# A change to a kernel

A Trainium2 kernel in raw Bass. Each change is traced through the code before it is run; then its result is given, and at the end why.

## The inputs

From the reference program:

~~~python
kernel_name = 'mk_vit_tower_d2_tok_img1024_r4_6803d2'
~~~

The reference program's inputs, by name, type and shape:

~~~text
x: float32 [16, 3, 96, 96]
L0_tok_W: float32 [768, 256]
L0_attn_fwd_Wz: float32 [4, 256, 256]
L0_attn_fwd_bz: float32 [4, 256]
L0_attn_fwd_Wh: float32 [4, 256, 256]
L0_attn_fwd_bh: float32 [4, 256]
L0_attn_bwd_Wz: float32 [4, 256, 256]
L0_attn_bwd_bz: float32 [4, 256]
L0_attn_bwd_Wh: float32 [4, 256, 256]
L0_attn_bwd_bh: float32 [4, 256]
L0_attn_fusion_W: float32 [256, 512]
L0_attn_fusion_b: float32 [256]
L0_attn_ln_gamma: float32 [256]
L0_attn_ln_beta: float32 [256]
L0_ffn_gate_w: float32 [8, 256]
L0_ffn_gate_up_proj: float32 [8, 2048, 256]
L0_ffn_down_proj: float32 [8, 256, 1024]
L1_attn_wq: float32 [8, 256, 64]
L1_attn_wk: float32 [8, 256, 64]
L1_attn_wv: float32 [8, 256, 64]
L1_attn_wo: float32 [8, 64, 256]
L1_attn_w_lr: float32 [256, 2]
L1_attn_w_target: float32 [256, 256]
L1_attn_w_gates: float32 [256, 8]
L1_attn_rms_w: float32 [256]
L1_ffn_ln1_g: float32 [256]
L1_ffn_ln1_b: float32 [256]
L1_ffn_w1: float32 [1024, 256]
L1_ffn_b1: float32 [1024]
L1_ffn_ln2_g: float32 [1024]
L1_ffn_ln2_b: float32 [1024]
L1_ffn_w2: float32 [256, 1024]
L1_ffn_b2: float32 [256]
~~~

## The kernel

This version passes the check below. Parts that the changes do not touch are left out, as marked.

~~~python
from contextlib import ExitStack
import concourse.bass as bass
from concourse import mybir
F32 = mybir.dt.float32
F32R = mybir.dt.float32r
ALU = mybir.AluOpType
ACT = mybir.ActivationFunctionType
AX_X = mybir.AxisListType.X
P = 128
B, S = 16, 36
T = B * S
H = 256
KH = H // P
NT = T // 2
TT = 96
JT = NT // TT
FLAT = 768
KF = FLAT // P
L = 4
UNITS = 4
STEPS = L * UNITS
E = 8
I = 1024
KI = I // P
HEADS, DH = 8, 64
AT = 2 * S
NAT = T // AT
EPS = 1e-5
RMS_EPS = 1.1920928955078125e-07
# ... lines 30 to 34 left out
V_BZ, V_BH, V_GAM, V_BET, V_FB, V_RMS = 0, 16, 32, 34, 36, 38
V_L1G, V_L1B, V_B1, V_GB2, V_B2, V_N = 40, 42, 44, 52, 68, 70
LN_IN = 0
LN_GRU = 2
LN_MOE = 18
LN_ATT = 20
LN_MLP = 22
LN_OUT = 24
LN_ALL = 24
def tower(nc, patches, w_tok, w_gru, w_fus, vecs, w_gate, w_up, w_down, w_qkv, w_gates, w_o, w_1, w_2, out):
    with ExitStack() as ctx:
        def sb(name, shape, dt=F32):
            return ctx.enter_context(nc.sbuf_tensor(name, shape, dt))
        def sem(name):
            return ctx.enter_context(nc.semaphore(name))
        bank = ctx.enter_context(nc.psum_tensor("bank", [P, 8, 512], F32))
# ... lines 51 to 53 left out
        wf = sb("wf", [P, 4, H])
        vec = sb("vec", [P, V_N])
# ... lines 56 to 60 left out
        wdn2 = sb("wdn2", [P, 2, KI, H])
        wdn = [wdn2[:, i] for i in range(2)]
        ident = sb("ident", [P, P])
        ones = sb("ones", [P, P])
        identr = sb("identr", [TT, TT], F32R)
# ... lines 66 to 71 stand in the diff
        cmask = sb("cmask", [AT, AT])
        ranks = sb("ranks", [P, E])
        h = sb("h", [P, KH, T])
        xn = sb("xn", [P, KH, T])
        zz = [sb(f"zz{i}", [P, KH, NT]) for i in range(2)]
        aa = [sb(f"aa{i}", [P, KH, NT]) for i in range(2)]
        tt = [sb(f"tt{i}", [P, KH, NT]) for i in range(2)]
        gru_y = sb("gru_y", [P, UNITS, KH, NT])
        gru_x = sb("gru_x", [P, UNITS, KH, NT])
        yy = [gru_y[:, i] for i in range(UNITS)]
        xx = [gru_x[:, i] for i in range(UNITS)]
        sq = [sb(f"sq{i}", [P, KH, NT]) for i in range(2)]
        stat = [sb(f"stat{i}", [TT, 6]) for i in range(2)]
        msq = [sb(f"msq{i}", [TT, 3]) for i in range(2)]
        var = [sb(f"var{i}", [TT, 3]) for i in range(2)]
# ... lines 87 to 92 stand in the diff
        s_in = [sem(f"s_in{k}") for k in range(KF)]
        s_const = sem("s_const")
# ... lines 95 to 100 stand in the diff
        s_stc = sem("s_stc")
        s_ve = sem("s_ve")
        s_pow = sem("s_pow")
        s_rm = sem("s_rm")
        s_bc = sem("s_bc")
        s_norm = sem("s_norm")
        s_aff = sem("s_aff")
# ... lines 108 to 113 stand in the diff
        chain = [0]
        def link(dve, ins):
            chain[0] += 1
            ins.then_inc(s_v, 1)
            dve.wait_ge(s_v, chain[0])
        def bias_column(s):
            l, _, d, _ = unit(s)
            return (l * 2 + d) * 2
        def both(x):
# ... lines 123 to 131 stand in the diff
            if LN_GRU <= i < LN_MOE:
                return yy[(i - LN_GRU) % UNITS]
            return h[:, :, half(i % 2)]
        def ln_target(i):
            if LN_GRU <= i < LN_MOE:
                return yy[(i - LN_GRU) % UNITS]
            return xn[:, :, half(i % 2)]
# ... lines 139 to 149 left out
        before = sb("before", [TT, TT])
# ... lines 151 to 170 left out
        s_rbp = sem("s_rbp"); s_rb = [sem(f"s_rb{n}") for n in range(2)]; s_xtp = sem("s_xtp"); s_xt = sem("s_xt"); s_add = sem("s_add")
# ... lines 172 to 188 left out
        s_ptp = sem("s_ptp"); s_pt = sem("s_pt"); s_o = sem("s_o"); s_oc = sem("s_oc")
# ... lines 190 to 213 left out
        def _(sp):
# ... lines 215 to 218 left out
            for l in range(L):
                sp.dma_start(wg[:, l], w_gru[l].rearrange("d g (k p) n -> p d g k n", p=P)).then_inc(s_load[f"wg{l}"], 16)
            sp.dma_start(wf[:], w_fus.rearrange("(k p) n -> p k n", p=P)).then_inc(s_load["wf"], 16)
            sp.dma_start(wr[:], w_gate.rearrange("(k p) n -> p k n", p=P)).then_inc(s_load["wr"], 16)
            def experts_load(c):
                for i in range(2):
                    sp.dma_start(wup[i][:], w_up[i].rearrange("(k p) n -> p k n", p=P)).then_inc(s_upw[c][i], 16)
                    sp.dma_start(wdn[i], w_down[i].rearrange("(k p) n -> p k n", p=P)).then_inc(s_dnw[c][i], 16)
                    if c == 0 and i == 0:
                        sp.wait_ge(s_tok, 4)
                        sp.dma_start(wqkv, w_qkv.rearrange("(k p) n -> p k n", p=P)).then_inc(s_load["wqkv"], 16)
                        sp.dma_start(wo, w_o.rearrange("(k p) n -> p k n", p=P)).then_inc(s_load["wo"], 16)
                        sp.dma_start(wga[:], w_gates.rearrange("(k p) n -> p k n", p=P)).then_inc(s_load["wga"], 16)
                with sp.Fori(1, NP) as pair:
                    for i in range(2):
                        sp.wait_ge(ps[c]["gu"], pair * 2 * KI + (i - 1) * KI)
                        sp.dma_start(wup[i][:], w_up[pair * 2 + i].rearrange("(k p) n -> p k n", p=P))\
                          .then_inc(s_upw[c][i], 16)
                        sp.wait_ge(ps[c]["dmm"], pair * 2 + (i - 1))
# ... lines 238 to 245 left out
            sp.wait_ge(s_add, 2)
            sp.dma_start(w1, w_1.rearrange("(k p) n -> p k n", p=P)).then_inc(s_load["w1"], 16)
            sp.dma_start(w2, w_2.rearrange("(k p) n -> p k n", p=P)).then_inc(s_load["w2"], 16)
# ... lines 249 to 253 left out
        def _(pool):
            pool.memset(ident[:], 0.0).then_inc(s_const, 1)
# ... lines 256 to 273 left out
            pool.affine_select(out=cmask[:, 0:S], in_=cmask[:, 0:S], compare_op=ALU.is_gt, fill=MASKED, base=S,
                               pattern=[[0, S]], channel_multiplier=-1).then_inc(s_const, 1)
            def power(i):
                pool.wait_ge(s_ve, i + 1)
# ... lines 278 to 317 stand in the diff
                to = sq[i % 2][:, 0, :]
                for m in range(1, KI):
# ... lines 320 to 322 left out
                    pool.tensor_tensor(to, gsq[n][:, 0, :] if m == 1 else to, gsq[n][:, m, :], ALU.add)\
                        .then_inc(s_acc, 1)
# ... lines 325 to 363 stand in the diff
                    for m in range(KH):
                        last = pe.matmul(bank[:, 2 * n + m, 0:NT], wt[:, k, m * P:(m + 1) * P],
                                         xp[:, k, half(n)], start=(k == 0), stop=(k == KF - 1))
# ... lines 367 to 379 stand in the diff
                        last = pe.matmul(bank[:, 2 * n + m, 0:NT], wf[:, k, m * P:(m + 1) * P],
                                         xx[2 * n + k // 2][:, k % 2, :], start=(k == 0), stop=(k == 3))
                last.then_inc(s_fus, 1)
            def products(s, g):
                l, u, d, n = unit(s)
                if g == 0:
                    if l == 0:
                        pe.wait_ge(s_norm, n + 1)
                    else:
                        pe.wait_ge(s_aff, s - UNITS + 1)
                    if u == 0:
                        pe.wait_ge(s_load[f"wg{l}"], 16)
                if s == 0 and g == 1:
                    pe.wait_ge(s_norm, 2)
                if s >= 1:
                    pe.wait_ge((s_gz, s_gt)[g], s)
                for m in range(KH):
                    for k in range(KH):
                        src = xn[:, k, half(n)] if l == 0 else xx[u][:, k, :]
# ... lines 399 to 422 stand in the diff
                for k in range(KH):
                    last = pe.matmul(bank[0:TT, 7, j * E:(j + 1) * E], xn[:, k, j * TT:(j + 1) * TT], wr[:, k, :],
                                     start=(k == 0), stop=(k == KH - 1))
            last.then_inc(s_logit, 1)
            for j in range(6):
                for m in range(KH):
# ... lines 429 to 435 stand in the diff
            pe.matmul(bank[0:TT, 7, 0:6 * E], before[:], flat(msk), start=True, stop=False)
            pe.matmul(bank[0:TT, 7, 0:6 * E], ones[0:TT, 0:TT], flat(pre), start=False, stop=True).then_inc(s_rank, 1)
            stay_warm(22, 4)
            pe.wait_ge(s_xt, 6)
            pe.wait_ge(s_rk, 1)
            for j in range(6):
                last = pe.matmul(bank[0:E, j // JT, j % JT * TT:(j % JT + 1) * TT], rk[:, j, :], identr[:],
# ... lines 443 to 445 left out
            pe.transpose(bank[0:1, 7, 0:TT], rmx[:], ident[0:TT, 0:TT]).then_inc(s_rmt, 1)
# ... lines 447 to 517 left out
            def experts(c):
# ... lines 519 to 539 left out
                stay_warm(5, 4)
                turn_down(c, E - 1)
                stay_warm(14, 4)
                scatter(c, E - 1, 1)
            experts(0)
            pe.wait_ge(s_flag, 1)
# ... lines 546 to 554 stand in the diff
                n, c, m = q // 8, q % 8 // 4, q % 4
                if q % 8 == 0:
                    pe.wait_ge(s_aff, affine_count(LN_ATT + n))
                if q == 2:
                    pe.wait_ge(s_norm, LN_ATT + 2)
# ... lines 560 to 578 left out
            pe.wait_ge(s_vgc, NAT)
            pe.wait_ge(s_ge, NAT)
# ... lines 581 to 602 left out
            def values(t):
                pe.wait_ge(s_pt, t + 1)
                if t >= 2:
                    pe.wait_ge(s_oc, t - 1)
# ... lines 607 to 614 left out
            def project(n):
                pe.wait_ge(s_load["wo"], 16)
                pe.wait_ge(s_oc, (n + 1) * NAT // 2)
# ... lines 618 to 633 left out
            for t in range(NAT):
                if t + 2 < NAT:
                    scores(t + 2)
                else:
                    pe.wait_ge(s_scf, t + 1)
                    stay_warm(7, (0, 5)[t % 2], AT)
                if t >= 1:
                    values(t - 1)
                turn(t)
                if t == NAT - 2:
# ... lines 644 to 658 stand in the diff
                if m == 0:
                    pe.wait_ge(s_xs, n + 1)
                if q >= 2:
                    pe.wait_ge(s_gel, q - 1)
                for k in range(KH):
                    for part in (xh[n], xl[n]):
                        last = pe.matmul(bank[:, m % 2, 0:NT], q1[:, k, m * P:(m + 1) * P], part[:, k, :],
                                         start=(k == 0 and part is xh[n]), stop=(k == KH - 1 and part is xl[n]))
                last.then_inc(s_u, 1)
            def outward(q):
                n, k = q // KI, q % KI
                pe.wait_ge(s_ys, q + 1)
                if q == 0:
                    pe.wait_ge(s_norm, LN_MLP + 2)
                if q == KI:
                    stay_warm(10)
                    pe.wait_ge(s_norm, LN_OUT + 1)
                yh_, yl_ = yh[q % YB], yl[q % YB]
                for m in range(KH):
                    for part in (yh_, yl_):
                        last = pe.matmul(bank[:, 2 + m, 0:NT], q2[:, k, m * P:(m + 1) * P], part,
                                         start=(k == 0 and part is yh_), stop=(k == KI - 1 and part is yl_))
                last.then_inc(s_w2, 1)
            def close(n):
# ... lines 683 to 689 stand in the diff
                    outward(q - 2)
                if q == KI + 1:
                    close(0)
                    stay_warm(14)
                    ln_spread(LN_OUT)
# ... lines 695 to 701 left out
            for n in range(2):
                pe.wait_ge(s_fin, n + 1)
                for j in range(JT):
                    t = n * JT + j
                    if t >= 2:
                        pe.wait_ge(s_trc, t - 1)
                    for m in range(KH):
                        last = pe.transpose(bank[0:TT, t % 2, m * P:(m + 1) * P],
                                            h[:, m, t * TT:(t + 1) * TT], ident[:])
# ... lines 711 to 721 stand in the diff
                    if LN_GRU <= i < LN_MOE:
                        src, dst = yy[(i - LN_GRU) % UNITS][:, m, :], xx[(i - LN_GRU) % UNITS][:, m, :]
                    else:
                        src = dst = xn[:, m, half(i % 2)]
                    last = sc_.activation(dst, src, ACT.Identity, scale=vec[:, gain + m:gain + m + 1],
                                          bias=vec[:, shift + m:shift + m + 1] if shift is not None else 0.0)
                last.then_inc(s_aff, 1)
# ... lines 729 to 762 stand in the diff
            for j in range(6):
                sc_.wait_ge(s_xtp, j + 1)
                sc_.activation(xth[:, j, :], bank[0:TT, TURN_BANKS[j], 0:H], ACT.Copy).then_inc(s_xh, 1)
            def rank_rows():
                for e in range(E):
                    sc_.wait_ge(s_rbp, 2 * e + 1)
                    sc_.activation(rkb[:, e, half(0)], bank[:, 2 * e % 4, 0:NT], ACT.Copy).then_inc(s_rb[0], 1)
# ... lines 770 to 782 left out
            def sigmoids(c, x, i):
                for m in range(KI):
# ... lines 785 to 787 left out
                    sc_.activation(sg[m % 2], bank[:, 4 + m % 2, 0:C], ACT.Sigmoid).then_inc(ps[c]["sig"], 1)
# ... lines 789 to 804 left out
            with sc_.If(sc_.value_load(flag[0:1, 0:1]) > 0):
                for c in range(1, PASSES):
# ... lines 807 to 813 stand in the diff
            sc_.wait_ge(s_load["w2"], 16)
            sc_.activation(qtmp[:, 0, :], w1.rearrange("p k n -> p (k n)"), ACT.Abs,
# ... lines 816 to 818 left out
            for q in range(16):
                n, c, m = q // 8, q % 8 // 4, q % 4
                sc_.wait_ge(s_qk, q + 1)
                sc_.activation((qt, kt)[c][:, m, half(n)], bank[:, q % 4, 0:NT], ACT.Copy,
                               scale=DH ** -0.5 if c == 0 else 1.0).then_inc(s_qkc, 1)
            for t in range(NAT):
                sc_.wait_ge(s_vg, t + 1)
                sc_.activation(gex[:, t, :], bank[0:AT, 2 * (t % 2) + 1, 0:HEADS], ACT.Exp, scale=-1.0).then_inc(s_ge, 1)
                sc_.activation(vt[:, t, :], bank[0:AT, 2 * (t % 2), :], ACT.Copy).then_inc(s_vgc, 1)
            def keep_out(t):
                sc_.wait_ge(s_o, t + 1)
                sc_.activation(ot[:, :, t * AT:(t + 1) * AT],
                               bank[:, (4, 7)[t % 2], 0:4 * AT].rearrange("p (e t) -> p e t", e=4),
                               ACT.Copy).then_inc(s_oc, 1)
            for t in range(NAT + 1):
# ... lines 834 to 836 left out
                if t >= 1:
                    sc_.wait_ge(s_ptp, t)
                    if t >= 3:
                        sc_.wait_ge(s_o, t - 2)
                    sc_.activation(pt[(t - 1) % 2][:].rearrange("p (b e) t -> p b (e t)", b=2),
# ... lines 842 to 850 stand in the diff
            def mean_part(n):
                sc_.wait_ge(s_gb, 1)
                sc_.wait_ge(s_bc, LN_OUT + n + 1)
                for m in range(KH):
                    last = sc_.activation((zz, tt)[n][1][:, m, :], bank[:, 6, 0:NT], ACT.Identity, scale=gb[:, m, 0:1],
                                          bias=gbn[:, m:m + 1])
                last.then_inc(s_mg, 1)
            for n in range(2):
                for m in range(KI):
# ... lines 860 to 863 left out
                    sc_.activation(gy[n][:, m, :], bank[:, m % 2, 0:NT], ACT.Gelu, scale=wsi[:, 0:1],
                                   bias=vec[:, V_B1 + m:V_B1 + m + 1]).then_inc(s_gel, 1)
                    sc_.wait_ge(s_gel, q + 1)
                    sc_.activation(gsq[n][:, m, :], gy[n][:, m, :], ACT.Square).then_inc(s_gsq, 1)
            mean_part(1)
            for t in range(6):
                sc_.wait_ge(s_tr, t + 1)
                sc_.activation(oc[:, t, :], bank[0:TT, t % 2, 0:H], ACT.Copy).then_inc(s_trc, 1)
        @block.vector
        def _(dve):
# ... lines 874 to 910 stand in the diff
            dve.tensor_copy(identr[:], ident[0:TT, 0:TT])
            dve.tensor_copy(identb[:], ident[0:AT, 0:AT])
            dve.tensor_copy(cmask4[:].rearrange("p (e t) -> p e t", e=4),
                            cmask[:].rearrange("p (o t) -> p o t", o=1).broadcast_to([AT, 4, AT])).then_inc(s_vconst, 1)
            for n in range(2):
                for m in range(KH):
# ... lines 917 to 967 stand in the diff
                    last = dve.scalar_tensor_tensor(out=h[:, m, half(n)], in0=bank[:, 2 * n + m, 0:NT],
# ... lines 969 to 975 stand in the diff
            dve.wait_ge(s_logit, 1)
            link(dve, dve.tensor_reduce(mx1[:], lg, AX_X, ALU.max))
            dve.tensor_tensor(pr[:], lg, over(mx1[:]), ALU.subtract).then_inc(s_max, 2)
            dve.wait_ge(s_exp, 1)
            link(dve, dve.tensor_reduce(mx1[:], pr[:], AX_X, ALU.add))
            link(dve, dve.reciprocal(mx1[:], mx1[:]))
            link(dve, dve.tensor_tensor(pr[:], pr[:], over(mx1[:]), ALU.mult))
            dve.wait_ge(s_const, 12)
            prefer = ranks[0:TT, :].rearrange("p (o e) -> p o e", o=1).broadcast_to([TT, 6, E])
            def rows_low(j):
                dve.wait_ge(s_xh, j + 1)
                dve.tensor_tensor(xtl[:, j, :], bank[0:TT, TURN_BANKS[j], 0:H], xth[:, j, :].bitcast(F32),
                                  ALU.subtract).then_inc(s_xt, 1)
            def beside(ins, j):
                chain[0] += 1
                ins.then_inc(s_v, 1)
                rows_low(j)
                dve.wait_ge(s_v, chain[0])
# ... lines 994 to 1005 left out
            for j in range(1, 6):
                ins = dve.tensor_tensor(pre[:, j, :], pre[:, j - 1, :], msk[:, j - 1, :], ALU.add)
                link(dve, ins) if j < 5 else ins.then_inc(s_msk, 1)
# ... lines 1009 to 1012 left out
            dve.tensor_scalar(rk[:], keys[:], -1.0, None, ALU.add).then_inc(s_rk, 1)
# ... lines 1014 to 1022 left out
            def rank_rows():
# ... lines 1024 to 1028 left out
                for e in range(E):
                    dve.wait_ge(s_rbp, 2 * e + 2)
                    dve.tensor_copy(rkb[:, e, half(1)], bank[:, (2 * e + 1) % 4, 0:NT]).then_inc(s_rb[1], 1)
# ... lines 1032 to 1106 left out
            for n in range(2):
                for m in range(KH):
                    last = dve.tensor_tensor(h[:, m, half(n)], bank[:, 2 * m + n, 0:NT], h[:, m, half(n)], ALU.add)
                last.then_inc(s_add, 1)
# ... lines 1111 to 1115 left out
            for c, (w, q) in enumerate(((w1, q1), (w2, q2))):
                flat = w.rearrange("p k n -> p (k n)")
                dve.tensor_scalar(qtmp[:, 0, :], flat, ws[:, c:c + 1], -0.5, ALU.mult, ALU.is_lt).then_inc(s_v, 1)
                dve.tensor_scalar(qtmp[:, 1, :], flat, ws[:, c:c + 1], 0.5, ALU.mult, ALU.is_gt).then_inc(s_v, 1)
                chain[0] += 2
                dve.wait_ge(s_v, chain[0])
                ins = dve.tensor_tensor(q[:].rearrange("p k n -> p (k n)"), qtmp[:, 1, :], qtmp[:, 0, :], ALU.subtract)
# ... lines 1123 to 1125 left out
            dve.tensor_tensor(vl[:], gbv, vh[:].bitcast(F32), ALU.subtract).then_inc(s_q2, 1)
            def softmax_in(t):
# ... lines 1128 to 1133 left out
                dve.tensor_tensor(x.rearrange("p (b e) t -> p b e t", b=2), s4,
                                  rmax[t % 2][:].rearrange("p (b e o) -> p b e o", b=2, o=1).broadcast_to([AT, 2, 4, AT]),
                                  ALU.subtract).then_inc(s_scf, 1)
            def softmax_out(t):
# ... lines 1138 to 1143 left out
                dve.tensor_tensor(x[:], x[:], rden[:].rearrange("p (e o) -> p e o", o=1).broadcast_to([AT, HEADS, AT]),
                                  ALU.mult).then_inc(s_pn, 1)
            softmax_in(0)
            for t in range(NAT):
# ... lines 1148 to 1150 left out
                if t == 0:
# ... lines 1152 to 1156 left out
                    dve.tensor_scalar(gbn[:], gb[:, :, 1], -1.0, None, ALU.mult).then_inc(s_gb, 1)
            def add_attention(n):
                dve.wait_ge(s_wo, n + 1)
                dve.tensor_tensor(h[:, :, half(n)], bank[:, 2 * n:2 * n + 2, 0:NT], h[:, :, half(n)],
                                  ALU.add).then_inc(s_ha, 1)
            def split_rows(n):
                dve.wait_ge(s_aff, affine_count(LN_MLP + n))
# ... lines 1164 to 1176 stand in the diff
                n, k = q // KI, q % KI
                dve.wait_ge(s_gel, q + 1)
                if q >= YB:
                    dve.wait_ge(s_w2, q - YB + 1)
                g2 = vec[:, V_GB2 + 2 * k:V_GB2 + 2 * k + 1]
                high = dve.tensor_scalar(yh[q % YB], gy[n][:, k, :], g2, None, ALU.mult)
                high.then_inc(s_v, 1)
                chain[0] += 1
                if k >= 1:
                    to, i = ysum[n], LN_OUT + n
                    if k == 1:
                        dve.wait_ge(s_st, i - 1)
                    else:
                        dve.wait_ge(s_accy, n * (KI - 1) + k - 1)
                    dve.tensor_tensor(to, gy[n][:, 0, :] if k == 1 else to, gy[n][:, k, :], ALU.add).then_inc(s_accy, 1)
                dve.wait_ge(s_v, chain[0])
                dve.scalar_tensor_tensor(out=yl[q % YB], in0=gy[n][:, k, :], scalar=g2, in1=yh[q % YB].bitcast(F32),
                                         op0=ALU.mult, op1=ALU.subtract).then_inc(s_ys, 1)
            def take_product(n):
                dve.wait_ge(s_w2, (n + 1) * KI)
                dve.wait_ge(s_bc, LN_OUT + n + 1)
                tmp, root = zz[0] if n == 0 else tt[0], aa[n]
                link(dve, dve.tensor_copy(root[:, 0, :], bank[:, 5, 0:NT]))
                dve.scalar_tensor_tensor(out=tmp[:], in0=bank[:, 2:4, 0:NT], scalar=wsi[:, 1:2],
                                         in1=root[:, 0:1, :].broadcast_to([P, KH, NT]), op0=ALU.mult,
                                         op1=ALU.mult).then_inc(s_norm, 1)
            def close(n):
                tmp, tmp2 = (zz, tt)[n]
                dve.wait_ge(s_norm, LN_OUT + n + 1)
                dve.wait_ge(s_mg, n + 1)
                link(dve, dve.tensor_tensor(tmp[:], tmp[:], tmp2[:], ALU.subtract))
                dve.tensor_tensor(h[:, :, half(n)], h[:, :, half(n)], tmp[:], ALU.add).then_inc(s_fin, 1)
# ... lines 1209 to 1220 stand in the diff
    import numpy as np
    import concourse.bacc as bacc
    from concourse.bass_utils import run_bass_kernel_spmd
# ... lines 1224 to 1229 left out
    bias = [np.stack([a["L0_attn_fwd_b" + g], a["L0_attn_bwd_b" + g]], 1) for g in "zh"]
# ... lines 1231 to 1249 left out
~~~

## The check

Each version is built for the chip and then run in the instruction-level simulator with its race detector on. The run must end, and the outputs must be finite and agree with the reference within bounds. A version can fail by a data race, a semaphore race, a deadlock, NaN or inf, wrong values, a read of memory that it has not written, or a refusal by the build. The simulator fills memory that was never written with NaN and refuses most reads of bytes that still belong to an earlier tile. The race detector takes semaphore waits and drains, with what follows from them, as order. Queue order serves between TensorE's matmuls and transposes, except in the row-tile case below; on another engine it does not order a compute instruction's write after an earlier compute instruction's read, whatever the distance. It also counts as data races, when nothing orders them, two engines on one PSUM bank and 32-partition quadrant, reads included; two matmuls from different row tiles of one tiling mode into one bank and quadrant; and two Pool instructions in which different Q7 cores both read or both write the same 16 partitions, the cores being counted from each operand's start partition. A wait on an engine's compute instruction covers its earlier compute instructions. Most reads of SBUF or PSUM bytes last written under another tensor's name are refused, padding included.

## Change 1, to the kernel above

~~~diff
--- before.py
+++ after.py
@@ -66,6 +66,7 @@
         cmask4 = sb("cmask4", [AT, 4 * AT], mybir.dt.bfloat16)
         identb = sb("identb", [AT, AT], mybir.dt.bfloat16)
         mean_h = sb("mean_h", [P, 1])
+        avg = sb("avg", [P, P])
         mean_i = sb("mean_i", [P, 1])
         half_neg = sb("half_neg", [P, JT])
         nbz = sb("nbz", [P, 16])
@@ -87,6 +88,7 @@
         ve = [sb(f"ve{i}", [TT, 3]) for i in range(2)]
         rm = [sb(f"rm{i}", [TT, 6]) for i in range(2)]
         scratch = sb("scratch", [P, max(4 * C, T)])
+        ac = scratch[:, 0:KH * NT]
         ysum = [scratch[:, i * NT:(i + 1) * NT] for i in range(2)]
         s_load = {n: sem("s_load_" + n) for n in
                   ("xp", "wt", "wg0", "wg1", "wg2", "wg3", "wf", "vec", "wr", "wqkv", "wga", "wo", "w1", "w2")}
@@ -95,6 +97,8 @@
         s_vconst = sem("s_vconst")
         s_tok = sem("s_tok")
         s_h0 = sem("s_h0")
+        s_mean = sem("s_mean")
+        s_cen = sem("s_cen")
         s_sq = sem("s_sq")
         s_pre = sem("s_pre")
         s_st = sem("s_st")
@@ -108,6 +112,7 @@
         s_zmm = sem("s_zmm"); s_hmm = sem("s_hmm")
         s_gz = sem("s_gz"); s_gt = sem("s_gt")
         s_clip = sem("s_clip"); s_edge = sem("s_edge")
+        s_nb = sem("s_nb"); s_scan = sem("s_scan")
         s_y = sem("s_y")
         s_fus = sem("s_fus"); s_hf = sem("s_hf")
         s_v = sem("s_v")
@@ -123,9 +128,18 @@
             return x[:].rearrange("p k t -> p (k t)")
         def unit(s):
             return s // UNITS, s % UNITS, s % 2, (s % UNITS) // 2
-        def spread_place(i):
-            apart = not LN_GRU <= i < LN_MOE and i < LN_OUT and i % 2 == 1
-            return [bank[:, b, 0:NT] for b in ((2, 3) if apart else (5, 6))]
+        def spread_bank(i):
+            if LN_GRU <= i < LN_MOE:
+                return 5 + i % 2
+            return 5 if i % 2 == 0 else 7
+        def mean_bank(i):
+            if LN_GRU <= i < LN_MOE:
+                return 7
+            return 6 + i % 2
+        def stat_bank(i):
+            if LN_GRU <= i < LN_MOE or i % 2 == 0 or i >= LN_OUT:
+                return 4
+            return 6
         def half(n):
             return slice(n * NT, (n + 1) * NT)
         def ln_source(i):
@@ -278,40 +292,22 @@
                 if i >= 2:
                     pool.wait_ge(s_bc, i - 1)
                 pool.tensor_tensor(rm[i % 2][:, 0:3], ve[i % 2][:], half_neg[0:TT, :], ALU.pow).then_inc(s_pow, 1)
-            def add_input(i, ready):
-                pool.wait_ge(*ready)
-                if i >= 2:
-                    pool.wait_ge(s_st, i - 1)
-                y = ln_source(i)
-                pool.tensor_tensor(ysum[i % 2], y[:, 0, :], y[:, 1, :], ALU.add).then_inc(s_pre, 1)
-            def add_squares(i):
-                pool.wait_ge(s_sq, i + 1)
-                pool.tensor_tensor(sq[i % 2][:, 0, :], sq[i % 2][:, 0, :], sq[i % 2][:, 1, :], ALU.add).then_inc(s_pre, 1)
-            def pair(i, ready, step=1):
-                for n in range(2):
-                    add_input(i + n, (ready, (n + 1) * step))
-                    add_squares(i + n)
-                for n in range(2):
-                    power(i + n)
-            pair(LN_IN, s_h0, 2)
-            for s in range(STEPS + 2):
-                if s >= 2:
-                    power(LN_GRU + s - 2)
-                if 1 <= s <= STEPS:
-                    add_input(LN_GRU + s - 1, (s_y, s))
-                if s < STEPS:
-                    d, y = s % 2, aa[s % 2]
-                    first = 0 if d == 0 else S - 1
+            for i in range(2):
+                power(LN_IN + i)
+            for it in range(STEPS + 4):
+                if 0 <= it - 3 < STEPS:
+                    power(LN_GRU + it - 3)
+                if 0 <= it - 1 < STEPS:
+                    s = it - 1
+                    first = 0 if s % 2 == 0 else S - 1
                     pool.wait_ge(s_clip, s + 1)
-                    pool.memset(both(y)[:, first::S], 0.0).then_inc(s_edge, 1)
-                if 1 <= s <= STEPS:
-                    add_squares(LN_GRU + s - 1)
-            pair(LN_MOE, s_hf)
-            pair(LN_ATT, s_add)
-            for n in range(2):
-                add_input(LN_MLP + n, (s_ha, n + 1))
-                add_squares(LN_MLP + n)
-                power(LN_MLP + n)
+                    pool.memset(ac[:, first::S], 0.0).then_inc(s_edge, 1)
+                if 0 <= it - 2 < STEPS:
+                    i = LN_GRU + it - 2
+                    pool.wait_ge(s_sq, i + 1)
+                    pool.tensor_tensor(sq[i % 2][:, 0, :], sq[i % 2][:, 0, :], sq[i % 2][:, 1, :], ALU.add).then_inc(s_pre, 1)
+            for i in range(LN_MOE, LN_OUT):
+                power(i)
             for n in range(2):
                 i = LN_OUT + n
                 pool.wait_ge(s_st, i - 1)
@@ -325,39 +321,56 @@
                 power(i)
         @block.tensor
         def _(pe):
-            def ln_sums(i, mean=mean_h):
-                if mean is mean_h:
-                    pe.wait_ge(s_pre, 2 * (i + 1))
-                if i >= 1:
-                    pe.wait_ge(s_stc, i)
-                for c, src in enumerate((ysum[i % 2], sq[i % 2][:, 0, :])):
-                    for j in range(JT):
-                        last = pe.matmul(bank[0:TT, 4, c * JT + j:c * JT + j + 1], src[:, j * TT:(j + 1) * TT], mean[:],
-                                         start=True, stop=True)
-                last.then_inc(s_st, 1)
             def stay_warm(count, b=7, rows=P):
                 for _ in range(count):
                     pe.matmul(bank[0:rows, b, 0:NT], zero16[:, 0:rows], zero16[:], start=True, stop=True)
+            def ln_mean(i, src):
+                for k in range(KH):
+                    last = pe.matmul(bank[:, mean_bank(i), 0:NT], avg[:], src[:, k, :], start=(k == 0), stop=(k == KH - 1))
+                last.then_inc(s_mean, 1)
+            def ln_square(i):
+                added = LN_GRU <= i < LN_MOE
+                if added:
+                    pe.wait_ge(s_pre, i - LN_GRU + 1)
+                else:
+                    pe.wait_ge(s_sq, i + 1)
+                if i >= 1:
+                    pe.wait_ge(s_ve, i)
+                for j in range(JT):
+                    for k in range(1 if added else KH):
+                        last = pe.matmul(bank[0:TT, stat_bank(i), j:j + 1], sq[i % 2][:, k, j * TT:(j + 1) * TT], mean_h[:],
+                                         start=(k == 0), stop=(added or k == KH - 1))
+                last.then_inc(s_st, 1)
+            def out_sums(i):
+                pe.wait_ge(s_stc, i - LN_OUT)
+                for c, src in enumerate((ysum[i % 2], sq[i % 2][:, 0, :])):
+                    for j in range(JT):
+                        last = pe.matmul(bank[0:TT, 4, c * JT + j:c * JT + j + 1], src[:, j * TT:(j + 1) * TT], mean_i[:],
+                                         start=True, stop=True)
+                last.then_inc(s_st, 1)
             def ln_spread(i):
-                pe.wait_ge(s_rm, i + 1)
+                pe.wait_ge((s_pow if i < LN_OUT else s_rm), i + 1 if i < LN_OUT else i - LN_OUT + 1)
                 if i >= 2:
-                    pe.wait_ge(s_norm, i if LN_GRU < i < LN_MOE or i > LN_OUT else i - 1)
-                place = spread_place(i)
-                for c in range(2):
+                    pe.wait_ge(s_norm, i if i > LN_OUT else i - 1)
+                for c in range(1 if i < LN_OUT else 2):
+                    b = spread_bank(i) if i < LN_OUT else 5 + c
                     for j in range(JT):
-                        last = pe.matmul(place[c][:, j * TT:(j + 1) * TT],
-                                         rm[i % 2][:, c * JT + j:c * JT + j + 1].broadcast_to([TT, P]),
-                                         ident[0:TT, 0:TT], start=True, stop=True)
+                        last = pe.transpose(bank[:, b, j * TT:(j + 1) * TT],
+                                            rm[i % 2][:, c * JT + j:c * JT + j + 1].broadcast_to([TT, P]), ident[0:TT, 0:TT])
                 last.then_inc(s_bc, 1)
-            def ln_pair(i):
-                stay_warm(10)
-                ln_sums(i)
-                stay_warm(9)
-                ln_sums(i + 1)
-                stay_warm(6)
+            def ln_pair(i, ready, step=1):
+                for n in range(2):
+                    pe.wait_ge(ready, (n + 1) * step)
+                    ln_mean(i + n, h[:, :, half(n)])
+                stay_warm(8, 4)
+                ln_square(i)
+                stay_warm(4, 5)
+                pe.wait_ge(s_cen, i + 2)
+                ln_square(i + 1)
+                stay_warm(5, 5)
                 ln_spread(i)
                 ln_spread(i + 1)
-                stay_warm(10)
+                stay_warm(10, 4)
             for k in range(KF):
                 pe.wait_ge(s_in[k], 32)
                 for n in range(2):
@@ -367,13 +380,11 @@
                         if k == KF - 1:
                             last.then_inc(s_tok, 1)
             pe.wait_ge(s_const, 12)
-            pe.wait_ge(s_vconst, 6)
-            ln_pair(LN_IN)
+            pe.wait_ge(s_vconst, 7)
+            ln_pair(LN_IN, s_h0, 2)
             def fuse(n):
                 pe.wait_ge((s_gz, s_gt)[n], STEPS)
                 for k in range(4):
-                    if n == 1 and k == 2:
-                        stay_warm(14)
                     if k % 2 == 0:
                         pe.wait_ge(s_aff, STEPS - UNITS + 2 * n + k // 2 + 1)
                     for m in range(KH):
@@ -399,24 +410,45 @@
                         last = pe.matmul(bank[:, 2 * g + m, 0:NT], wg[:, l, d, g, k, m * P:(m + 1) * P], src,
                                          start=(k == 0), stop=(k == KH - 1))
                 last.then_inc((s_zmm, s_hmm)[g], 1)
-            for s in range(STEPS + 2):
-                if s < STEPS:
-                    products(s, 0)
-                if s == STEPS + 1:
-                    stay_warm(9)
-                if s >= 2:
-                    ln_sums(LN_GRU + s - 2)
-                if s < STEPS:
-                    products(s, 1)
-                if s == STEPS:
-                    stay_warm(25)
-                if s == STEPS + 1:
-                    pe.wait_ge(s_load["wf"], 16)
-                    fuse(0)
-                if s >= 2:
-                    ln_spread(LN_GRU + s - 2)
+            for it in range(STEPS + 2):
+                if it < STEPS:
+                    products(it, 0)
+                if 0 <= it - 3 < STEPS:
+                    ln_spread(LN_GRU + it - 3)
+                if it < STEPS:
+                    products(it, 1)
+                if it == STEPS + 1:
+                    stay_warm(8, 0)
+                if 0 <= it - 2 < STEPS:
+                    ln_square(LN_GRU + it - 2)
+                if 0 <= it - 1 < STEPS:
+                    s = it - 1
+                    if it >= STEPS:
+                        stay_warm(6, 0)
+                    if s < UNITS:
+                        pe.wait_ge(s_scan, s + 1)
+                    else:
+                        pe.wait_ge(s_y, s - UNITS + 1)
+                    if s >= 1:
+                        pe.wait_ge(s_cen, LN_GRU + s)
+                    ln_mean(LN_GRU + s, yy[s % UNITS])
+            pe.wait_ge(s_load["wf"], 16)
+            fuse(0)
+            ln_spread(LN_MOE - 1)
+            pe.wait_ge(s_hf, 1)
+            ln_mean(LN_MOE, h[:, :, half(0)])
+            stay_warm(6, 4)
             fuse(1)
-            ln_pair(LN_MOE)
+            ln_square(LN_MOE)
+            pe.wait_ge(s_hf, 2)
+            ln_mean(LN_MOE + 1, h[:, :, half(1)])
+            ln_spread(LN_MOE)
+            pe.wait_ge(s_cen, LN_MOE + 2)
+            stay_warm(8, 4)
+            ln_square(LN_MOE + 1)
+            stay_warm(8, 4)
+            ln_spread(LN_MOE + 1)
+            stay_warm(6, 4)
             pe.wait_ge(s_load["wr"], 16)
             for j in range(6):
                 pe.wait_ge(s_norm, LN_MOE + j // JT + 1)
@@ -429,7 +461,6 @@
                     last = pe.transpose(bank[0:TT, TURN_BANKS[j], m * P:(m + 1) * P], xn[:, m, j * TT:(j + 1) * TT],
                                         ident[:])
                 last.then_inc(s_xtp, 1)
-            pe.wait_ge(s_stc, LN_MOE + 2)
             stay_warm(26, 4)
             pe.wait_ge(s_msk, 1)
             flat = lambda x: x[:].rearrange("p j e -> p (j e)")
@@ -546,9 +577,8 @@
             with pe.If(pe.value_load(flag[0:1, 0:1]) > 0):
                 for c in range(1, PASSES):
                     experts(c)
-            stay_warm(18)
-            pe.wait_ge(s_add, 2)
-            ln_pair(LN_ATT)
+            stay_warm(18, 4)
+            ln_pair(LN_ATT, s_add)
             pe.wait_ge(s_load["wqkv"], 16)
             pe.wait_ge(s_load["wga"], 16)
             for q in range(16):
@@ -644,15 +674,19 @@
                     project(0)
             stay_warm(6, 5)
             values(NAT - 1)
-            pe.wait_ge(s_oc, NAT - 1)
-            ln_sums(LN_MLP)
+            pe.wait_ge(s_ha, 1)
+            ln_mean(LN_MLP, h[:, :, half(0)])
             project(1)
+            pe.wait_ge(s_oc, NAT)
+            ln_square(LN_MLP)
+            pe.wait_ge(s_ha, 2)
+            ln_mean(LN_MLP + 1, h[:, :, half(1)])
             ln_spread(LN_MLP)
-            stay_warm(7)
-            ln_sums(LN_MLP + 1)
-            stay_warm(14)
+            stay_warm(8, 4)
+            pe.wait_ge(s_cen, LN_MLP + 2)
+            ln_square(LN_MLP + 1)
+            stay_warm(9, 4)
             ln_spread(LN_MLP + 1)
-            pe.wait_ge(s_stc, LN_MLP + 2)
             stay_warm(10, 4)
             def hidden(q):
                 n, m = q // KI, q % KI
@@ -683,7 +717,7 @@
                 stay_warm(10)
                 pe.wait_ge(s_acc, (n + 1) * (KI - 1))
                 pe.wait_ge(s_accy, (n + 1) * (KI - 1))
-                ln_sums(LN_OUT + n, mean_i)
+                out_sums(LN_OUT + n)
             for q in range(2 * KI):
                 hidden(q)
                 if 2 <= q < KI + 2:
@@ -711,11 +745,11 @@
                     last.then_inc(s_tr, 1)
         @block.scalar
         def _(sc_):
-            def squares(i, ready):
-                sc_.wait_ge(*ready)
+            def squares(i):
+                sc_.wait_ge(s_cen, i + 1)
                 if i >= 2:
                     sc_.wait_ge(s_st, i - 1)
-                sc_.activation(sq[i % 2][:], ln_source(i), ACT.Square).then_inc(s_sq, 1)
+                sc_.activation(sq[i % 2][:], ln_target(i), ACT.Square).then_inc(s_sq, 1)
             def affine(i, gain, shift):
                 sc_.wait_ge(s_norm, i + 1)
                 for m in range(KH):
@@ -729,34 +763,34 @@
             sc_.wait_ge(s_vconst, 2)
             sc_.activation(awake[:], mean_h[0:1, :], ACT.Sigmoid)
             for i in range(2):
-                squares(i, (s_h0, 2 * i + 2))
+                squares(i)
             sc_.wait_ge(s_load["vec"], 16)
-            sc_.wait_ge(s_vconst, 5)
-            for s in range(STEPS + 3):
-                if 1 <= s <= STEPS:
-                    c = bias_column(s - 1)
-                    sc_.wait_ge(s_hmm, s)
+            sc_.wait_ge(s_vconst, 6)
+            for it in range(STEPS + 4):
+                if it < STEPS:
+                    c = bias_column(it)
+                    if it >= 2:
+                        sc_.wait_ge(s_nb, it - 1)
+                        sc_.wait_ge(s_clip, it - 1)
+                    sc_.wait_ge(s_zmm, it + 1)
                     for m in range(KH):
-                        last = sc_.activation(tt[(s - 1) % 2][:, m, :], bank[:, 2 + m, 0:NT], ACT.Tanh,
+                        last = sc_.activation(aa[it % 2][:, m, :], bank[:, m, 0:NT], ACT.Sigmoid, scale=-1.0,
+                                              bias=nbz[:, c + m:c + m + 1])
+                    last.then_inc(s_gz, 1)
+                if 0 <= it - 3 < STEPS:
+                    affine(LN_GRU + it - 3, V_GAM, V_BET)
+                if it < STEPS:
+                    if it >= 2:
+                        sc_.wait_ge(s_nb, it - 1)
+                    sc_.wait_ge(s_hmm, it + 1)
+                    for m in range(KH):
+                        last = sc_.activation(tt[it % 2][:, m, :], bank[:, 2 + m, 0:NT], ACT.Tanh,
                                               bias=vec[:, V_BH + c + m:V_BH + c + m + 1])
                     last.then_inc(s_gt, 1)
-                if s >= 3:
-                    affine(LN_GRU + s - 3, V_GAM, V_BET)
-                if s < STEPS:
-                    c = bias_column(s)
-                    if s >= 2:
-                        sc_.wait_ge(s_y, s - 1)
-                    sc_.wait_ge(s_zmm, s + 1)
-                    for m in range(KH):
-                        sc_.activation(aa[s % 2][:, m, :], bank[:, m, 0:NT], ACT.Sigmoid, scale=-1.0,
-                                       bias=nbz[:, c + m:c + m + 1])
-                        last = sc_.activation(zz[s % 2][:, m, :], bank[:, m, 0:NT], ACT.Sigmoid,
-                                              bias=vec[:, V_BZ + c + m:V_BZ + c + m + 1])
-                    last.then_inc(s_gz, 1)
-                if 1 <= s <= STEPS:
-                    squares(LN_GRU + s - 1, (s_y, s))
+                if 0 <= it - 1 < STEPS:
+                    squares(LN_GRU + it - 1)
             for n in range(2):
-                squares(LN_MOE + n, (s_hf, n + 1))
+                squares(LN_MOE + n)
             sc_.wait_ge(s_max, 2)
             sc_.activation(pr[:], pr[:], ACT.Exp).then_inc(s_exp, 1)
             sc_.activation(awake[:], mean_h[0:1, :], ACT.Sigmoid)
@@ -807,7 +841,7 @@
                     sc_.wait_ge(ps[c - 1]["scat"], E)
                     experts(c)
             for n in range(2):
-                squares(LN_ATT + n, (s_add, n + 1))
+                squares(LN_ATT + n)
             for n in range(2):
                 affine(LN_ATT + n, V_RMS, None)
             sc_.wait_ge(s_load["w1"], 16)
@@ -842,9 +876,9 @@
                                    bank[0:AT, 2:4, 0:4 * AT], ACT.Copy).then_inc(s_pt, 1)
                 if t >= 2:
                     keep_out(t - 2)
-            squares(LN_MLP, (s_ha, 1))
             keep_out(NAT - 1)
-            squares(LN_MLP + 1, (s_ha, 2))
+            squares(LN_MLP)
+            squares(LN_MLP + 1)
             sc_.activation(awake[:], mean_h[0:1, :], ACT.Gelu)
             for n in range(2):
                 affine(LN_MLP + n, V_L1G, V_L1B)
@@ -874,37 +908,42 @@
             dve.memset(ones[:], 1.0).then_inc(s_vconst, 1)
             dve.memset(mean_h[:], 1.0 / H).then_inc(s_vconst, 1)
             dve.memset(mean_i[:], 1.0 / I).then_inc(s_vconst, 1)
+            dve.memset(avg[:], 1.0 / H).then_inc(s_vconst, 1)
             dve.memset(asum[:], 0.0).then_inc(s_vconst, 1)
             dve.wait_ge(s_load["vec"], 16)
             dve.tensor_scalar(nbz[:], vec[:, V_BZ:V_BZ + 16], -1.0, None, ALU.mult).then_inc(s_vconst, 1)
-            def ln_var(i):
-                e2 = {LN_ATT: RMS_EPS, LN_MLP: EPS}.get(i - i % 2)
+            def out_var(i):
                 stat_, msq_, var_, ve_ = (x[i % 2] for x in (stat, msq, var, ve))
                 dve.wait_ge(s_st, i + 1)
                 dve.tensor_copy(stat_[:], bank[0:TT, 4, 0:6]).then_inc(s_stc, 1)
-                dve.wait_ge(s_stc, i + 1)
+                dve.wait_ge(s_stc, i - LN_OUT + 1)
                 link(dve, dve.tensor_tensor(msq_[:], stat_[:, 0:3], stat_[:, 0:3], ALU.mult))
                 link(dve, dve.tensor_tensor(var_[:], stat_[:, 3:6], msq_[:], ALU.subtract))
-                if e2 is None:
-                    dve.tensor_scalar(ve_[:], var_[:], 0.0, EPS, ALU.max, ALU.add).then_inc(s_ve, 1)
-                else:
-                    link(dve, dve.tensor_scalar(var_[:], var_[:], 0.0, 1.0 + e2, ALU.max, ALU.mult))
-                    dve.tensor_scalar(ve_[:], var_[:], e2 * EPS, None, ALU.add).then_inc(s_ve, 1)
-            def ln_root(i):
+                dve.tensor_scalar(ve_[:], var_[:], 0.0, EPS, ALU.max, ALU.add).then_inc(s_ve, 1)
+            def out_root(i):
                 x = rm[i % 2]
                 dve.wait_ge(s_pow, i + 1)
                 dve.tensor_tensor(x[:, 3:6], stat[i % 2][:, 0:3], x[:, 0:3], ALU.mult).then_inc(s_rm, 1)
+            def wide(b):
+                return bank[:, b:b + 1, 0:NT].broadcast_to([P, KH, NT])
+            def ln_center(i):
+                dve.wait_ge(s_mean, i + 1)
+                dve.tensor_tensor(ln_target(i), ln_source(i), wide(mean_bank(i)), ALU.subtract).then_inc(s_cen, 1)
+            def ln_eps(i):
+                e2 = {LN_ATT: RMS_EPS, LN_MLP: EPS}.get(i - i % 2)
+                gain, shift = (1.0, EPS) if e2 is None else (1.0 + e2, e2 * EPS)
+                dve.wait_ge(s_st, i + 1)
+                if i >= 2:
+                    dve.wait_ge(s_pow, i - 1)
+                dve.tensor_scalar(ve[i % 2][:], bank[0:TT, stat_bank(i), 0:3], gain, shift, ALU.mult, ALU.add).then_inc(s_ve, 1)
             def ln_norm(i):
                 dve.wait_ge(s_bc, i + 1)
-                src, dst = ln_source(i), ln_target(i)
-                root, shift = [x.rearrange("p (o t) -> p o t", o=1).broadcast_to([P, KH, NT]) for x in spread_place(i)]
-                link(dve, dve.tensor_tensor(dst, src, root, ALU.mult))
-                dve.tensor_tensor(dst, dst, shift, ALU.subtract).then_inc(s_norm, 1)
+                dve.tensor_tensor(ln_target(i), ln_target(i), wide(spread_bank(i)), ALU.mult).then_inc(s_norm, 1)
             def ln_pair(i):
                 for n in range(2):
-                    ln_var(i + n)
+                    ln_center(i + n)
                 for n in range(2):
-                    ln_root(i + n)
+                    ln_eps(i + n)
                 for n in range(2):
                     ln_norm(i + n)
             dve.wait_ge(s_const, 12)
@@ -917,51 +956,39 @@
                     dve.wait_ge(s_tok, 2 * n + m + 1)
                     dve.tensor_copy(h[:, m, half(n)], bank[:, 2 * n + m, 0:NT]).then_inc(s_h0, 1)
             ln_pair(LN_IN)
-            for s in range(STEPS + 3):
-                i = LN_GRU + s - 3
-                if s >= 3:
-                    dve.wait_ge(s_bc, i + 1)
-                    scaled = dve.tensor_tensor(ln_target(i), ln_source(i),
-                                               bank[:, 5:6, 0:NT].broadcast_to([P, KH, NT]), ALU.mult)
-                    scaled.then_inc(s_v, 1)
-                    chain[0] += 1
-                    scaled = chain[0]
-                if 1 <= s <= STEPS:
-                    l, u, d, n = unit(s - 1)
-                    z, a, t, y = zz[(s - 1) % 2], aa[(s - 1) % 2], tt[(s - 1) % 2], yy[u]
-                    dve.wait_ge(s_gt, s)
-                    dve.tensor_tensor(z[:], z[:], t[:], ALU.mult).then_inc(s_v, 1)
-                    chain[0] += 1
-                    taken = chain[0]
-                if s >= 3:
-                    dve.wait_ge(s_v, scaled)
-                    dve.tensor_tensor(ln_target(i), ln_target(i), bank[:, 6:7, 0:NT].broadcast_to([P, KH, NT]),
-                                      ALU.subtract).then_inc(s_norm, 1)
-                if 1 <= s <= STEPS:
-                    dve.wait_ge(s_v, taken)
-                    dve.wait_ge(s_edge, s)
-                    if s >= 5:
-                        dve.wait_ge(s_aff, s - 4)
-                    to = y if l == 0 else t
+            for it in range(STEPS + 4):
+                if 0 <= it - 1 < STEPS:
+                    s = it - 1
+                    l, u, d, n = unit(s)
+                    a, t, b, y = aa[s % 2], tt[s % 2], zz[s % 2], yy[u]
+                    dve.wait_ge(s_gt, s + 1)
+                    if s >= 2:
+                        dve.wait_ge(s_scan, s - 1)
+                    dve.scalar_tensor_tensor(out=b[:], in0=a[:], scalar=1.0, in1=t[:], op0=ALU.subtract,
+                                             op1=ALU.mult).then_inc(s_nb, 1)
+                    dve.wait_ge(s_nb, s + 1)
+                    dve.wait_ge(s_edge, s + 1)
+                    to = y if l == 0 else b
                     rev = slice(None) if d == 0 else slice(None, None, -1)
-                    scan = dve.tensor_tensor_scan(both(to)[:, rev], both(a)[:, rev], both(z)[:, rev], 0.0,
-                                                  ALU.mult, ALU.add)
-                    if l == 0:
-                        scan.then_inc(s_y, 1)
-                    else:
-                        scan.then_inc(s_v, 1)
-                        chain[0] += 1
-                        scan = chain[0]
-                if 2 <= s < STEPS + 2:
-                    ln_var(LN_GRU + s - 2)
-                if 1 <= s <= STEPS and l > 0:
-                    dve.wait_ge(s_v, scan)
-                    dve.tensor_tensor(y[:], t[:], xx[u], ALU.add).then_inc(s_y, 1)
-                if 2 <= s < STEPS + 2:
-                    ln_root(LN_GRU + s - 2)
-                if s < STEPS:
-                    dve.wait_ge(s_gz, s + 1)
-                    dve.tensor_scalar(aa[s % 2][:], aa[s % 2][:], 1e-8, 1.0, ALU.max, ALU.min).then_inc(s_clip, 1)
+                    scan = dve.tensor_tensor_scan(both(to)[:, rev], ac[:, rev], both(b)[:, rev], 0.0,
+                                                  ALU.mult, ALU.subtract)
+                    scan.then_inc(s_scan, 1)
+                if 0 <= it - 3 < STEPS:
+                    ln_norm(LN_GRU + it - 3)
+                if 0 <= it - 1 < STEPS:
+                    dve.wait_ge(s_scan, s + 1)
+                    if l > 0:
+                        dve.wait_ge(s_aff, s - 3)
+                        dve.tensor_tensor(y[:], b[:], xx[u], ALU.add).then_inc(s_y, 1)
+                if it < STEPS:
+                    dve.wait_ge(s_gz, it + 1)
+                    if it >= 1:
+                        dve.wait_ge(s_scan, it)
+                    dve.tensor_scalar(ac, both(aa[it % 2]), 1e-8, 1.0, ALU.max, ALU.min).then_inc(s_clip, 1)
+                if 0 <= it - 2 < STEPS:
+                    ln_eps(LN_GRU + it - 2)
+                if 0 <= it - 1 < STEPS:
+                    ln_center(LN_GRU + s)
             for n in range(2):
                 dve.wait_ge(s_fus, n + 1)
                 for m in range(KH):
@@ -969,7 +996,13 @@
                                                     scalar=vec[:, V_FB + m:V_FB + m + 1], in1=h[:, m, half(n)],
                                                     op0=ALU.add, op1=ALU.add)
                 last.then_inc(s_hf, 1)
-            ln_pair(LN_MOE)
+                ln_center(LN_MOE + n)
+                if n == 0:
+                    ln_norm(LN_MOE - 1)
+            ln_eps(LN_MOE)
+            ln_norm(LN_MOE)
+            ln_eps(LN_MOE + 1)
+            ln_norm(LN_MOE + 1)
             def over(x):
                 return x.broadcast_to([TT, 6, E])
             lg = bank[0:TT, 7, 0:6 * E].rearrange("p (j e) -> p j e", e=E)
@@ -1164,13 +1197,13 @@
                 link(dve, dve.tensor_copy(xh[n], xn[:, :, half(n)]))
                 dve.tensor_tensor(xl[n], xn[:, :, half(n)], xh[n].bitcast(F32), ALU.subtract).then_inc(s_xs, 1)
             add_attention(0)
-            ln_var(LN_MLP)
-            ln_root(LN_MLP)
+            ln_center(LN_MLP)
             add_attention(1)
+            ln_eps(LN_MLP)
+            ln_center(LN_MLP + 1)
             ln_norm(LN_MLP)
-            ln_var(LN_MLP + 1)
+            ln_eps(LN_MLP + 1)
             split_rows(0)
-            ln_root(LN_MLP + 1)
             ln_norm(LN_MLP + 1)
             split_rows(1)
             def split_hidden(q):
@@ -1209,12 +1242,12 @@
             for q in range(2 * KI):
                 split_hidden(q)
                 if q == KI + 1:
-                    ln_var(LN_OUT)
-                    ln_root(LN_OUT)
+                    out_var(LN_OUT)
+                    out_root(LN_OUT)
                     take_product(0)
-            ln_var(LN_OUT + 1)
+            out_var(LN_OUT + 1)
             close(0)
-            ln_root(LN_OUT + 1)
+            out_root(LN_OUT + 1)
             take_product(1)
             close(1)
 def kernel(**inputs):
~~~

### Trace

1. Hunks in order.
- Buffers: new `avg` [P,P]; `ac = scratch[:, 0:KH*NT]`.
- Semaphores: new `s_mean`, `s_cen`, `s_nb`, `s_scan`.
- `spread_bank`, `mean_bank` and `stat_bank` replace `spread_place`.
- Pool: `add_input` and `pair` go; the edge memset moves to `ac`; `power` runs at it-3.
- PE: `ln_mean`, `ln_square`, `out_sums`, new `ln_spread`, `ln_pair`; a new GRU loop; the MoE entry is unrolled, with the `LN_MOE - 1` spread after `fuse(0)`.
- PE at MoE/ATT/MLP: two `s_stc` waits go, and waits on `s_ha`, `s_oc` and `s_cen` come in.
- ACT: `squares` waits on `s_cen`; the GRU loop has one sigmoid per step.
- DVE: `avg` memset, `out_var`, `out_root`, `ln_center`, `ln_eps`, `ln_norm`; a new GRU loop; the MoE entry gains `ln_center` and an extra `ln_norm(LN_MOE - 1)`; MLP is reordered.

2. New operands. NT = 288, so `ac` needs 576 columns; `scratch` has at least T = 576. `ln_center` and `ln_norm` each have one PSUM input and an SBUF target. Pool touches only SBUF. `avg` adds 512 bytes per partition; the SBUF total cannot be formed because allocations are left out. The `s_vconst` thresholds rise by one each (PE 7, ACT 6), matching the added memset. These are legal on the printed lines.

3. First LN pair. `ln_mean(0)` writes bank 6 and `ln_mean(1)` bank 7. `ln_square(0)` writes bank 4. Does `ln_square(1)` in bank 6 meet the centre's read? `pe.wait_ge(s_cen, i + 2)` with i = 0 asks for 2, so both centres are finished. The spreads go to banks 5 and 7; `stay_warm(10, 4)` follows `s_pow` 1, which follows `ln_eps(0)`'s read of bank 4. Closed by those waits.

4. GRU, first trips. At it = 0 DVE clips into `ac` after `s_gz` 1. At it = 1 Pool waits `s_clip` 1 and clears the edges; DVE waits `s_gt` 1, writes `b`, waits `s_nb` 1 and `s_edge` 1, then scans. The next clip waits `s_scan` 1, so `ac` is free. ACT rewrites `aa` only after `s_nb` and `s_clip` at it-1. The new write of `b` two steps on follows `s_scan` waits that cover the earlier add on DVE.

5. GRU, middle trip s = 6 (l = 1). `ln_mean(8)` waits `s_y` 3 and `s_cen` 8; the count of `s_y` begins at s = 4, so s = 6 makes it 3. Bank 7 was last read by `ln_center(7)`, the eighth centre, so it is free. `ln_spread(8)` goes to bank 5 after `s_norm` 7, which covers norm(6), the earlier reader of bank 5. The y add waits `s_aff` 3, the affine of s = 2 that fills `xx[2]`. Ordered.

6. GRU tail, DVE. STEPS = 16, so `range(STEPS + 4)` runs it = 0..19. `if 0 <= it - 3 < STEPS: ln_norm(LN_GRU + it - 3)` holds for it = 3..18. At it = 18 it calls `ln_norm(2 + 15)`, which is `ln_norm(17)`. LN_MOE is 18, so `LN_MOE - 1` is also 17. Then in the fusion loop `if n == 0: ln_norm(LN_MOE - 1)` calls `ln_norm(17)` again. Is either call excluded by a guard? Neither is; both execute.

7. Does the first call get stuck? It waits `s_bc` 18. PE runs `fuse(0)` first, which waits `s_gz` 16 and `s_aff` 13 and 14, then `ln_spread(17)`, which waits `s_pow` 18 and `s_norm` 16. Pool's `power(17)` runs at it = 18 after `s_ve` 18, supplied by `ln_eps(17)` at it = 17. None of these needs the first norm(17), so it proceeds and brings `s_norm` to 18. No deadlock.

8. What the second call touches. `ln_target(17)` is `yy[(17 - 2) % 4] = yy[3]`; the call reads and writes it in place. ACT at its it = 18 runs `affine(17)`: it waits `s_norm` 18, met by the first call, and reads `yy[3]` into `xx[3]`. Does anything order that read before the second DVE write? Between the two norms DVE waits `s_fus` 1 (PE `fuse(0)`, needing at most `s_aff` 14) and `s_mean` 19. The latter comes from `ln_mean(18)`, after `s_hf` 1 and before `fuse(1)`. The `s_aff` 16 wait, the one that follows `affine(17)`, is in `fuse(1)` at k = 2, later in PE's queue. The second call's own `s_bc` 18 came from the spread before `affine(17)`. So no path exists: ACT's read and DVE's write of `yy[3]` are unordered.

9. The second call's other operand is bank `5 + 17 % 2 = 6`. `mean_bank(18)` is also 6, and `ln_mean(18)` has overwritten it, so the second product would use a mean, not a root. If ACT reads late, `xx[3]` is wrong as well.

10. Counts afterward. The extra call raises `s_norm` to 19 before `ln_norm(18)`. PE's `pe.wait_ge(s_norm, LN_MOE + j // JT + 1)` at j = 0 asks for 19, already met. PE's `ln_spread(19)` asks only for 18 and `s_pow` 20; `s_pow` 20 follows `ln_eps(19)`, which DVE issues after norm(18), though for j = 3 the wait of 20 is met by norm(18), not norm(19). The logit matmuls then read `xn` half 1 while `ln_norm(19)` can still write it. A second unordered pair follows.

11. Remaining places. `ln_pair(LN_ATT, s_add)` uses the same bank scheme as step 3. At MLP `ln_mean` waits `s_ha` for each half, and `ln_square(LN_MLP)` follows `s_oc` NAT. `out_sums` waits `s_stc` 0 and then 1, consistent with `out_var` alone incrementing it. Readers of `scratch` inside the experts are left out. Nothing here precedes the tail.

12. Weighing. The first fault met is the duplicated `ln_norm(17)`, whose write of `yy[3]` has no order against `affine(17)`; the absence of a path holds on every schedule. The early `s_norm` counts and possible wrong values come after it. The forecast is a data race on `gru_y` between ACT and DVE.

Verdict before the run: it fails with a data race (chance of passing: 4 in 100).

### Result

The version failed with a data race.

~~~text
RaceCondition: Single-core race (core 0)
WRITE(gru_y) without proper synchronization with prior op READ(gru_y) which is Activation instruction #114, but this WRITE is only synchronized with Activation instructions through #111.
Prior Instruction I-3990 : ACT Activation wait:S[s_norm]>=18 out=[dt.float32@gru_x_set+1728:[[2304, 128], [1, 288]]] in=[dt.float32@gru_y_set+1728:[[2304, 128], [1, 288]], dt.float32@vec_set+34:[[70, 128], [1, 1]], dt.float32@vec_set+32:[[70, 128], [1, 1]], 0] func=ActivationFunctionType.Identity 
Current Instruction I-5124 : DVE TensorTensor wait:S[s_bc]>=18 out=[dt.float32@gru_y_set+1728:[[2304, 128], [1, 576]]] in=[dt.float32@gru_y_set+1728:[[2304, 128], [1, 576]], dt.float32@bank_set+3072:[[4096, 128], [0, 2], [1, 288]]] op=AluOpType.mult  update:S[s_norm]++1
~~~

## Trying a fix

Step 8 found it: I-5124 is the second `ln_norm(17)`, I-3990 `affine(17)`'s read of `yy[3]`. The loop's call must stay, because `ln_mean(18)` reuses bank 6. Corrected counts expose another overlap: logits write bank 7 after `s_norm` 19, while `ln_norm(19)` reads it; they need 20.

~~~diff
--- before.py
+++ after.py
@@ -452,5 +452,5 @@
             pe.wait_ge(s_load["wr"], 16)
             for j in range(6):
-                pe.wait_ge(s_norm, LN_MOE + j // JT + 1)
+                pe.wait_ge(s_norm, LN_MOE + 2)
                 for k in range(KH):
                     last = pe.matmul(bank[0:TT, 7, j * E:(j + 1) * E], xn[:, k, j * TT:(j + 1) * TT], wr[:, k, :],
@@ -998,6 +998,4 @@
                 last.then_inc(s_hf, 1)
                 ln_center(LN_MOE + n)
-                if n == 0:
-                    ln_norm(LN_MOE - 1)
             ln_eps(LN_MOE)
             ln_norm(LN_MOE)
~~~

With one `ln_norm(17)` left, `s_hf` 1 follows its read of bank 6, so `ln_mean(18)` may overwrite that bank. `s_norm` then reaches 20 only at `ln_norm(19)`, which frees bank 7 and finishes `xn` before the logits. Neither edit makes a cycle: `ln_norm(19)` needs `ln_spread(19)`, queued ahead of the logits. Faults that the first one hid remain the risk, chiefly in left-out expert and attention lines that use banks 4 to 7. A pass is likely. Chance of passing: 77 in 100.

The patched version passed the check.

The run confirms that the two hunks together build and pass; the version was not run on a chip. The deletion cures the reported fault. The bank 7 clash rests on code alone. The stricter wait gives up the overlap of the first three logit groups with `ln_norm(19)`, which the count of 19 allowed; the change's new LN scheme stays.

## Why change 1 failed

A write needs synchronization with an earlier read on another engine, as the message states. Before the change the DVE loop was the one place that normalised index 17. The odd MoE spread also used banks 2 and 3, so logits in bank 7 met no norm. The Trainium skill's big-picture page says engines run in parallel and meet through semaphores; a chip could therefore hand ACT overwritten values.

The trace in hindsight. Steps 6 and 8 decided it: the index reached twice, then no path from the affine's read to the second write. The message confirms the pair that step 8 named and, by `bank_set+3072`, the bank 6 of step 9.

Step 10's second fault, logits reading `xn` half 1 before `ln_norm(19)` ends, follows from the extra increment. It was not run by itself. In the patched version the wait for 20 is met by `ln_norm(19)`. Step 10 did not mention that the logits also write bank 7, which `spread_bank(19)` gives `ln_norm(19)` to read; that clash would have outlived the extra call. Step 11 did not take up the readers of `scratch` inside the experts beyond noting that they are left out; the pass shows no race there.

To carry over. When a pipelined loop's last stage moves by a step and a tail call is also added, list the indices each call site reaches. An in-place stage run twice rewrites a buffer its consumer was already released to read, which races unless the second run is ordered after that read, and it raises its counter early. When a stage moves to another PSUM bank, check that bank's next writer too.
